# A change to a kernel

A Trainium2 kernel in raw Bass. Each change is traced through the code before it is run; then its result is given, and at the end why.

## The inputs

From the reference program:

~~~python
kernel_name = 'mk_flamingo_gated_d1_seqx_r4_635fb9'
~~~

The reference program's inputs, by name, type and shape:

~~~text
x: float32 [32, 128, 512]
ctx_512: float32 [32, 128, 128]
g_xattn: float32 [1]
g_ffn: float32 [1]
L0_xattn_Wq: float32 [2048, 512]
L0_xattn_w_kc_q: float32 [16, 128, 384]
L0_xattn_w_kc_kv: float32 [16, 128, 128]
L0_xattn_W_qr: float32 [16, 384, 64]
L0_xattn_W_kr: float32 [16, 128, 64]
L0_xattn_Wo: float32 [512, 2048]
L0_ffn_router: float32 [512, 8]
L0_ffn_w_up_gate: float32 [8, 512, 704]
L0_ffn_w_down: float32 [8, 352, 512]
L0_ffn_shared_w_up_gate: float32 [512, 2816]
L0_ffn_shared_w_down: float32 [1408, 512]
~~~

## The kernel

This version passes the check below. Parts that the changes do not touch are left out, as marked.

~~~python
from contextlib import ExitStack
import concourse.bass as bass
from concourse import mybir
F32 = mybir.dt.float32
BF16 = mybir.dt.bfloat16
I32 = mybir.dt.int32
F16 = mybir.dt.float16
ALU = mybir.AluOpType
ACT = mybir.ActivationFunctionType
AX = mybir.AxisListType
P = 128
NB = 32
S = 128
D = 512
KT = D // P
H = 16
R = 64
DQ = 384
NPAIR = H // 2
UPB = 4
NU = NB * UPB
# ... lines 22 to 25 left out
E = 8
I = 352
# ... lines 28 to 33 left out
IW = [P, P, I - 2 * P]
# ... lines 35 to 37 left out
NS = E * TPX
IP = IT * P
TOKEN_MID = NB * S // 2
HI, LO = 0, 1
PASSES = ((HI, HI), (HI, LO), (LO, HI))
FIRST_STEP, LOOP_STEP, LOOPS, LAST_STEP = -24, 16, 5, 135
FFN_FIRST = 98
BODY = 16
def build(nc, x, kv_t, kv_n, gates, Wq, w_qk, W_qr, W_kr, w_kv, Wo_t, router, tables, ident, w_shared, w_expert,
          route_const, token_ids, out):
    ctx = ExitStack()
    with ctx:
        def sem(name):
            return ctx.enter_context(nc.semaphore(name))
# ... lines 52 to 56 left out
        def words(n):
            at = taken[0]
            taken[0] += (n + 7) // 8 * 8
            assert taken[0] <= ARENA, taken[0]
            return arena[:, at:at + n]
        def halves(region):
            return region.bitcast(BF16)
        ident_sb = words(P)
# ... lines 65 to 67 left out
        tanh_sb = words(2)
# ... lines 69 to 82 left out
        M_w = halves(M_region).rearrange("p (l h n) -> p l h n", l=2, h=H)
        BM_region = arena[:, bm_at:taken[0]]
        k_region = words(2 * NPAIR * 512)
# ... lines 86 to 90 left out
        kT = [halves(k_region[:, g * 2048:(g + 1) * 2048]).rearrange("p (l m n) -> p l m n", l=2, m=NPAIR)
              for g in range(2)]
        xT1_region = words(2 * KT * 256)
        xT1 = [halves(xT1_region[:, g * 1024:(g + 1) * 1024]).rearrange("p (l t n) -> p l t n", l=2, t=KT)
               for g in range(2)]
        kvT_region = words(2 * 256)
        kvT = [halves(kvT_region[:, g * 256:(g + 1) * 256]).rearrange("p (l n) -> p l n", l=2) for g in range(2)]
        kvN_region = words(2 * 256)
        kvN = [halves(kvN_region[:, g * 256:(g + 1) * 256]).rearrange("p (l b n) -> p l b n", l=2, b=2)
               for g in range(2)]
        kvT_raw = words(512).rearrange("p (r n) -> p r n", r=2)
        kvN_raw = words(256).rearrange("p (b n) -> p b n", b=2)
        rope_a = words(256)
        rope_b = words(256)
# ... lines 105 to 120 stand in the diff
        xn2_rows = [halves(words(D)).rearrange("p (l n) -> p l n", l=2) for _ in range(2)]
        stats = words(4 * 6).rearrange("p (c n) -> p c n", c=4)
        mean = words(4)
# ... lines 124 to 126 left out
        rstd = words(4)
        newton = words(4)
        work_region = arena[:, work_at:taken[0]]
        stage = words(2 * H * (D // 2 + 32))
        wqk_sb = stage[:, 0:3 * H * P].rearrange("p (t h k) -> p t h k", t=3, h=H)
        wqr_sb = stage[:, 3 * H * P:3 * H * (P + R)].rearrange("p (t h r) -> p t h r", t=3, h=H)
# ... lines 133 to 139 stand in the diff
        assert factor_at + 4 * (D + P) <= taken[0]
        mf_w = halves(arena[:, factor_at:factor_at + 4 * (D + P)]).rearrange("p (s l n) -> p s l n", s=4, l=2)
        wsh_raw = wo_wkv[:, 0:3 * PIECE].rearrange("p (s n) -> p s n", s=3)
        wsh = [halves(stage[:, i * SLICE:(i + 1) * SLICE]).rearrange("p (l n) -> p l n", l=2) for i in range(6)]
        wsh += [halves(k_region[:, i * SLICE:(i + 1) * SLICE]).rearrange("p (l n) -> p l n", l=2) for i in range(5)]
        wx = [halves(BM_region[:, i * XW:(i + 1) * XW]).rearrange("p (l n) -> p l n", l=2) for i in range(2)]
# ... lines 146 to 149 left out
        def reuse(n, r=1):
            at = used[r]
            used[r] += n
            assert used[r] <= spare[r].shape[1], (used, spare[r].shape)
            return spare[r][:, at:at + n]
# ... lines 155 to 180 left out
        score_bank = [bank("score0"), bank("score1")]
        t_bank = bank("t_bank")
        c_bank = bank("c_bank")
        o_bank = [bank("o0"), bank("o1")]
        p_bank = bank("p_bank")
# ... lines 186 to 192 stand in the diff
        xd_bank = [o_bank[0], o_bank[1]]
        x1_d = nc.dram_tensor("x1_d", [NB, S, D], F32, kind="Internal").ap()
        xn2_d = nc.dram_tensor("xn2_d", [NB * S, 2 * D], BF16, kind="Internal").ap()
        y_d = nc.dram_tensor("y_d", [8, S, D], F32, kind="Internal").ap()
        xrow_d = nc.dram_tensor("xrow_d", [E * CAP, D], F32, kind="Internal").ap()
# ... lines 198 to 208 left out
        xln_in, kvt_in, kvn_in = sem("xln_in"), sem("kvt_in"), sem("kvn_in")
        xres_in = [sem("xres_in0"), sem("xres_in1")]
        x1_out = [sem("x1_out0"), sem("x1_out1")]
# ... lines 212 to 218 stand in the diff
        l2_mm, l2_up, xn2_lo = sem("l2_mm"), sem("l2_up"), sem("xn2_lo")
        xn1_hi, xn1_lo = sem("xn1_hi"), sem("xn1_lo")
        xT1_in = [sem("xT1_in0"), sem("xT1_in1")]
        lg_mm, lg_up, xn2_hi = sem("lg_mm"), sem("lg_up"), sem("xn2_hi")
        stat1, stat2 = sem("stat1"), sem("stat2")
        rsqrt_step, xn1_ready, xn2_ready = sem("rsqrt_step"), sem("xn1_ready"), sem("xn2_ready")
# ... lines 225 to 240 left out
        turn_begun, pad_zero = sem("turn_begun"), sem("pad_zero")
# ... lines 242 to 247 left out
        def wait(eng, s, c, per, it):
            if it is None:
                if c > 0:
                    eng.wait_ge(s, c)
            else:
                assert c > 0
                eng.wait_ge(s, it * per + c)
        def at(c, per, it):
            return c if it is None else it * per + c
# ... lines 257 to 264 left out
        def within(i, n):
            return 0 <= i < n
        def head_of(hg, h):
            return 8 * (hg // 2) + 2 * h + hg % 2
# ... lines 269 to 284 left out
        def attention_over(eng):
            for s, c in ((o_mm, NB), (x1_done, NB), (lg_mm, NB), (lg_up, NB), (xn2_ready, NB), (xn2_lo, NB),
                         (ropeN_step, 6 * NG)):
                eng.wait_ge(s, c)
            for p in range(2):
                for s in (x1_out, xn2_out):
                    eng.wait_ge(s[p], 16 * NB // 2)
        @block.sync
# ... lines 293 to 298 stand in the diff
                        wait(sp, ropeT_step, 5 * g, 10, it)
                        sp.dma_start(kvT_raw, kv_t[at(g, 2, it)]).then_inc(kvt_in, 16)
                if m == 5:
                    g = (k + 11) // 8
                    if within(g, NG):
                        wait(sp, ropeN_step, 6 * g, 12, it)
                        sp.dma_start(kvN_raw, kv_n[at(g, 2, it)]).then_inc(kvn_in, 16)
# ... lines 306 to 312 stand in the diff
                        for s in range(2):
                            wait(sp, xn1_lo, 2 * g + s + 1, 4, it)
                            if it is not None:
                                sp.sem_inc(turn_begun, 1)
                            sp.dma_start_transpose(
                                xT1[g % 2].rearrange("p l t n -> p (l t) n")[:, :, s * S:(s + 1) * S],
                                xn1_rows[s].rearrange("p l n -> p (l n)")).then_inc(xT1_in[g % 2], 16)
                if m == 4:
                    g = k // 8 + 3
                    if within(g, NG) and g > 0:
                        wait(sp, xn1_lo, 2 * g, 4, it)
# ... lines 324 to 334 stand in the diff
                        wait(sp, xn2_lo, b + 1, 4, it)
                        sp.dma_start(xn2_b[at(b, 4, it)],
                                     xn2_rows[b % 2].rearrange("p l n -> p (l n)")).then_inc(xn2_out[b % 2], 16)
# ... lines 338 to 345 stand in the diff
            def load_xs(g, it, parts=range(4)):
                for i in parts:
                    sp.dma_start_transpose(xs[g % 2].rearrange("p l t n -> p (l t) n")[:, :, i * S:(i + 1) * S],
                                           xn2_g[at(g, 2, it), i * S:(i + 1) * S]).then_inc(xs_in[g % 2], 16)
            wo_h = Wo_t.rearrange("(h k) n -> h k n", h=H)
            def load_m(h):
                wait(sp, mf_lo, h - 3, 0, None)
                sp.dma_start(mf_ring[:, h % 4, 0:D], wo_h[h]).then_inc(wo_in[h % 4], 16)
                sp.dma_start(mf_ring[:, h % 4, D:], w_kv[h]).then_inc(wo_in[h % 4], 16)
            def load_wsh(n):
                sp.wait_ge(m_mm, H)
                wait(sp, wsh_lo, n - 2, 0, None)
                sp.dma_start(wsh_raw[:, n % 3, :], w_shared[n // 2, :, (n % 2) * PIECE:(n % 2 + 1) * PIECE])\
                    .then_inc(wsh_in[n % 3], 16)
            def load_wx(n, it):
                wait(sp, wx_lo, n - 1, 8, it)
                sp.dma_start(wx_raw[:, n % 2, :], w_x[at(n // 4, 2, it), n % 4]).then_inc(wx_in[n % 2], 16)
# ... lines 363 to 373 left out
            sp.dma_start(ident_sb, ident).then_inc(table_in, 16)
# ... lines 375 to 394 left out
            sp.wait_ge(scored, NU // 2)
# ... lines 396 to 417 left out
            def expert_step(k, it):
# ... lines 419 to 433 left out
                if within(i, NS):
                    wait(sp, xhl, i + 1, 20, it)
                    if it is not None:
                        sp.sem_inc(turn_begun, 1)
# ... lines 438 to 456 left out
            def shared_step(v, it):
# ... lines 458 to 467 left out
                if v >= 34 and m == 5 and g < 8:
                    wait(sp, y_out, 16 * 4 * (g + 2), 128, it)
                    sp.dma_start(y_sb, x1_t[at(g, 2, it)]).then_inc(y_in, 16)
                if m == 0 and 3 <= g < 7:
                    wait(sp, gu_mm, 11 * g, 22, it)
                    if it is not None:
                        sp.sem_inc(turn_begun, 1)
                    load_xs(g + 1, it)
            def store_out(t, c, it):
                wait(sp, comb_2, c + 1, 8, it)
                sp.dma_start(out[at(t, 8, it)], y_sb[:, t % 4, :]).then_inc(y_out, 16)
# ... lines 479 to 484 left out
        def _(pe):
            def step(k, it):
                m = k % 8
                u = k
                if within(u, NU):
                    b, hg = u // 4, u % 4
                    wait(pe, ct_lo, u + 1, 16, it)
                    if hg == 0:
                        wait(pe, x1_done, b - 1, 4, it)
                        if u == 0:
                            pe.wait_ge(m_lo, H)
# ... lines 496 to 529 stand in the diff
                        for n, (a, w) in enumerate(PASSES):
                            for s in range(2):
                                rows = slice(s * R, (s + 1) * R)
                                mm = pe.matmul(score_bank[s][:, i * S:(i + 1) * S], lhsT=qT[g % 2][rows, a, mp, cols],
                                               rhs=kT[g % 2][rows, w, mp, cols], start=(n == 0), stop=(n == 2))
                    mm.then_inc(scored, 1)
                q = k + 12
                if within(q, 8 * NG):
                    g, j = q // 8, q % 8
                    wait(pe, pr_lo, q if q >= 8 else q - 1, 16, it)
                    if q in (0, 1):
                        pe.wait_ge(b_lo, 4 + 4 * q)
                    if q == 1:
                        pe.wait_ge(kr_lo, 1)
                    if j == 0:
                        wait(pe, xT1_in[g % 2], 32 * (g // 2 + 1), 32, it)
                    if j == 1:
                        wait(pe, ropeT_step, 5 * (g + 1), 10, it)
                    for half in range(2):
# ... lines 549 to 551 left out
                        if j % 2 == 0:
                            for n in range(3 * KT):
                                t, (a, w) = n // 3, PASSES[n % 3]
                                mm = pe.matmul(o, lhsT=B_w[:, a, t, cols], rhs=xT1[g % 2][:, w, t, :],
                                               start=(n == 0), stop=(n == 3 * KT - 1))
                        else:
                            for n, (a, w) in enumerate(PASSES):
                                mm = pe.matmul(o, lhsT=Kr_w[:, a, cols], rhs=kvT[g % 2][:, w, :],
                                               start=(n == 0), stop=(n == 2))
                    mm.then_inc(pr_mm, 1)
# ... lines 562 to 565 left out
            def misc_free(b, bl, it):
                for s, c, top in ((l2_up, b, NB), (lg_up, bl, NB)):
                    wait(pe, s, min(c, top) if it is None else c, 4, it)
            def misc(k, it):
                m = k % 8
                c = k // 8
                if m in (4, 5):
                    b = 2 * (c - 1) + m - 4
                    if within(b, NB):
                        wait(pe, xn2_ready, b + 1, 4, it)
                        misc_free(b, 2 * (c - 1), it)
                        ln_transposes(xn2[:, b % 2, :], l2_mm)
                if m in (6, 7):
                    b = 2 * (c - 1) + m - 6
                    if within(b, NB):
                        wait(pe, l2_up, b + 1, 4, it)
                        misc_free(2 * c, b, it)
                        for t in range(KT):
                            mm = pe.matmul(m_bank[:, 0:E], lhsT=xT32[:, b % 2, t * P:(t + 1) * P],
                                           rhs=router_sb[:, t * E:(t + 1) * E], start=(t == 0), stop=(t == KT - 1))
                        mm.then_inc(lg_mm, 1)
            def ln_transposes(rows, done):
                for t in range(KT):
                    mm = pe.transpose(m_bank[:, t * P:(t + 1) * P], rows[:, t * P:(t + 1) * P], ident_sb)
                mm.then_inc(done, 1)
            def fuse_m(h):
# ... lines 592 to 596 left out
                for n, (a, w) in enumerate(PASSES):
                    mm = pe.matmul(o_bank[h % 2][:, :], lhsT=mf_w[:, h % 4, a, D:], rhs=mf_w[:, h % 4, w, 0:D],
                                   start=(n == 0), stop=(n == 2))
                mm.then_inc(m_mm, 1)
            for half in range(2):
                for h in range(8):
                    if h % 4 == 0:
                        pe.wait_ge(wa_in[2 * half + h // 4], 32)
                    for t in range(3):
                        mm = pe.matmul(ab_bank[half][:, h * R:(h + 1) * R], lhsT=wqk_sb[:, t, 8 * half + h, :],
# ... lines 607 to 611 left out
            for n in range(8):
# ... lines 613 to 620 left out
                for h in range(8):
                    for i, (a, w) in enumerate(PASSES):
                        mm = pe.matmul(ab_bank[(n + 2) % 4][:, h * R:(h + 1) * R],
# ... lines 624 to 627 left out
            def gate_up(v, it):
# ... lines 629 to 634 left out
                for c in range(2):
                    dst = (gate_bank, up_bank)[c][v % 2]
                    for n in range(3 * KT):
                        t, (a, w) = n // 3, PASSES[n % 3]
                        col = t * 2 * P + c * P
                        mm = pe.matmul(dst[:, :], lhsT=wsh[m][:, a, col:col + P], rhs=xs[g % 2][:, w, t, :],
                                       start=(n == 0), stop=(n == 3 * KT - 1))
                mm.then_inc(gu_mm, 1)
            def down(v, it):
# ... lines 644 to 647 left out
                for t in range(4):
                    for n, (a, w) in enumerate(PASSES):
                        mm = pe.matmul(acc_bank[t][:, :], lhsT=hsh[v % 2][:, a, t * P:(t + 1) * P],
# ... lines 651 to 667 left out
            for v in range(22):
# ... lines 669 to 676 left out
                if v == 14:
                    pe.wait_ge(h_mul, 13)
                    pe.wait_ge(onehots, 8)
                    for n in range(2 * NB):
                        mm = pe.matmul(gate_bank[0][:, 0:NS], lhsT=low_is[:, n // NB, n % NB, :],
                                       rhs=high_is[:, n // NB, n % NB, :], start=(n == 0), stop=(n == 2 * NB - 1))
                    mm.then_inc(slots_mm, 1)
# ... lines 684 to 697 left out
            def expert_gate_up(i, it):
# ... lines 699 to 703 left out
                for c, (banks, done) in enumerate(((gate_bank, xgate_mm), (up_bank, xup_mm))):
                    for n in range(3 * KT):
                        t, (a, w) = n // 3, PASSES[n % 3]
                        col = t * 2 * I + c * I
                        mm = pe.matmul(banks[i % 2][:, 0:I], lhsT=xgT[i % 4][:, a, t, :],
                                       rhs=wx[e % 2][:, w, col:col + I], start=(n == 0), stop=(n == 3 * KT - 1))
                    mm.then_inc(done, 1)
            def expert_down(i, it):
# ... lines 712 to 714 left out
                for j in range(IT):
                    for n, (a, w) in enumerate(PASSES):
                        col = KT * 2 * I + j * D
                        mm = pe.matmul(xd_bank[i % 2][:, :], lhsT=hxT[i % 4][0:IW[j], a, j, :],
                                       rhs=wx[e % 2][0:IW[j], w, col:col + D], start=(j == 0 and n == 0),
                                       stop=(j == IT - 1 and n == 2))
                mm.then_inc(xd_mm, 1)
# ... lines 722 to 732 left out
            for v in range(23, 89):
                shared_step(v)
        @block.scalar
# ... lines 736 to 760 stand in the diff
                        act.copy(M_w[:, HI, h, :], o_bank[h % 2][:, :]).then_inc(m_hi, 1)
                    for h in (2 * (k + 12) + 4, 2 * (k + 12) + 5):
                        if h < H:
                            upper_mf(h)
                c = k // 8
                if m == 2 and within(c + 2, NG):
                    g = c + 2
                    wait(act, xT1_in[(g - 1) % 2], 32 * ((g - 1) // 2 + 1), 32, it)
                    for s in range(2):
                        wait(act, xn1_ready, 2 * g + s + 1, 4, it)
                        act.copy(xn1_rows[s][:, HI, :], x_ln[:, s, :]).then_inc(xn1_hi, 1)
                if m in (4, 5):
                    b = 2 * (c - 1) + m - 4
                    if within(b, NB):
                        wait(act, xn2_ready, b + 1, 4, it)
                        wait(act, xn2_out[b % 2], 16 * (b // 2), 32, it)
                        act.copy(xn2_rows[b % 2][:, HI, :], xn2[:, b % 2, :]).then_inc(xn2_hi, 1)
                        wait(act, l2_mm, b + 1, 4, it)
                        act.copy(xT32[:, b % 2, :], m_bank[:, :]).then_inc(l2_up, 1)
                if m in (6, 7):
                    b = 2 * (c - 1) + m - 6
                    if within(b, NB):
                        wait(act, lg_mm, b + 1, 4, it)
# ... lines 784 to 791 stand in the diff
                act.copy(mf_w[:, h % 4, HI, :], mf_ring[:, h % 4, :]).then_inc(mf_hi, 1)
            def upper_piece(q, it):
                if within(q, 8 * NG):
                    wait(act, pr_mm, q + 1, 16, it)
                    g, j = q // 8, q % 8
                    jp = slice(2 * (j // 2), 2 * (j // 2) + 2)
                    dst = (qT, kT)[j % 2][g % 2]
                    if q == 9:
                        act.wait_ge(b_mm, 4)
                    act.copy(dst[:, HI, jp, :],
                             piece_bank(q)[:, :].rearrange("p (m n) -> p m n", m=2)).then_inc(pr_hi, 1)
            def split_wsh(n):
                act.wait_ge(wsh_in[n % 3], 16 * (n // 3 + 1))
                act.copy(wsh[n // 2][:, HI, (n % 2) * PIECE:(n % 2 + 1) * PIECE], wsh_raw[:, n % 3, :])\
                    .then_inc(wsh_hi, 1)
            def split_wx(n, it):
# ... lines 808 to 811 left out
                act.copy(wx[e % 2][:, HI, r * XPIECE:(r + 1) * XPIECE], wx_raw[:, n % 2, :]).then_inc(wx_hi, 1)
# ... lines 813 to 816 left out
            def upper_wq(h):
                if h % 4 == 0:
                    act.wait_ge(wq_in[h // 4], 16)
                act.copy(Wq_w[h // 8][:, HI, h % 8, :], Wq_sb[:, h, :]).then_inc(wq_hi, 1)
# ... lines 821 to 837 left out
            act.copy(Kr_w[:, HI, :], kr_stage).then_inc(kr_hi, 1)
            act.wait_ge(const_in, 64)
            act.activation(tanh_sb, gate_sb, ACT.Tanh).then_inc(tanh_done, 1)
# ... lines 841 to 851 left out
            for v in range(1, 22):
                if v == 4:
                    act.wait_ge(ranked, 1)
                    act.copy(rt_rank, gate_bank[0][:, 0:N8])
                    act.copy(rt_count, gate_bank[0][:, N8:2 * N8]).then_inc(rank_up, 1)
# ... lines 857 to 861 left out
                if v == 3:
                    act.wait_ge(gap_done, 1)
                    act.activation(rt_exp, rt_gap, ACT.Exp).then_inc(exp_done, 1)
# ... lines 865 to 868 left out
            def expert_step(k, it):
# ... lines 870 to 876 left out
                if within(i, NS):
                    wait(act, xd_mm, i + 1, 20, it)
                    wait(act, xo_out[i % 4], 16 * (i // 4), 80, it)
                    act.copy(xo[:, i % 4, :], xd_bank[i % 2][:, :]).then_inc(xo_up, 1)
# ... lines 881 to 889 left out
        def _(dve):
            def lower(dst, src, hi):
                return dve.tensor_tensor(dst, src, hi, ALU.subtract)
            def step(k, it):
                m = k % 8
                c = k // 8
                g2, g1 = c - 1, c + 2
                def links(*which):
# ... lines 898 to 904 stand in the diff
                links(*((1, 2) if m == 0 else (10, 11)))
                if k % 4 == 3 and within(k // 4, NB):
                    b = k // 4
                    wait(dve, o_mm, b + 1, 4, it)
# ... lines 909 to 932 stand in the diff
                    wait(dve, pr_hi, q + 1, 16, it)
                    g, j = q // 8, q % 8
                    jp = slice(2 * (j // 2), 2 * (j // 2) + 2)
                    dst = (qT, kT)[j % 2][g % 2]
                    lower(dst[:, LO, jp, :], piece_bank(q)[:, :].rearrange("p (m n) -> p m n", m=2),
                          dst[:, HI, jp, :]).then_inc(pr_lo, 1)
                if m == 2 and within(c + 2, NG):
                    for s in range(2):
                        wait(dve, xn1_hi, 2 * (c + 2) + s + 1, 4, it)
                        lower(xn1_rows[s][:, LO, :], x_ln[:, s, :], xn1_rows[s][:, HI, :]).then_inc(xn1_lo, 1)
# ... lines 943 to 945 left out
                if -12 <= k < -4:
                    for h in (2 * (k + 12), 2 * (k + 12) + 1):
                        dve.wait_ge(m_hi, h + 1)
                        lower(M_w[:, LO, h, :], o_bank[h % 2][:, :], M_w[:, HI, h, :]).then_inc(m_lo, 1)
# ... lines 950 to 961 stand in the diff
                v, y, n = var_eps[:, cols], rstd[:, cols], newton[:, cols]
                m_e, m_o, q_e, q_o = (stats[:, cols, f] for f in (1, 4, 2, 5))
                mu, dif = mean[:, cols], mean_dif[:, cols]
                if i == 1:
                    if has2:
                        wait(dve, stat2, 2 * g2 + 2, 4, it)
                    if has1:
                        wait(dve, stat1, 2 * g1 + 2, 4, it)
                    dve.tensor_tensor(mu, m_e, m_o, ALU.add)
                    dve.tensor_tensor(dif, m_e, m_o, ALU.subtract)
                    dve.tensor_tensor(v, q_e, q_o, ALU.add).then_inc(rsqrt_step, 1)
                    return
                wait(dve, rsqrt_step, RSQRT_OPS * g1 + i - 1, 2 * RSQRT_OPS, it)
                if i == 2:
                    dve.tensor_scalar(mu, mu, 0.5, None, ALU.mult)
# ... lines 977 to 990 left out
                elif i % 4 == 0:
                    ins = dve.tensor_scalar(n, n, -0.5, 1.5, ALU.mult, ALU.add)
                else:
                    ins = dve.tensor_tensor(y, y, n, ALU.mult)
                ins.then_inc(rsqrt_step, 1)
            def norms(g2, g1, it):
                if within(g2, NG) or within(g1, NG):
                    wait(dve, rsqrt_step, RSQRT_OPS * (g1 + 1), 2 * RSQRT_OPS, it)
                if within(g1, NG):
                    for s in range(2):
                        dve.tensor_scalar(x_ln[:, s, :], x_ln[:, s, :], mean[:, 2 + s:3 + s],
                                          rstd[:, 2 + s:3 + s], ALU.subtract, ALU.mult).then_inc(xn1_ready, 1)
                if within(g2, NG):
                    for s in range(2):
# ... lines 1005 to 1011 stand in the diff
                lower(A_w[:, LO, 8 * half:8 * half + 8, :].rearrange("p h r -> p (h r)"), ab_bank[half][:, :],
                      A_w[:, HI, 8 * half:8 * half + 8, :].rearrange("p h r -> p (h r)")).then_inc(a_lo, 1)
            def lower_wq(h):
                dve.wait_ge(wq_hi, h + 1)
                lower(Wq_w[h // 8][:, LO, h % 8, :], Wq_sb[:, h, :], Wq_w[h // 8][:, HI, h % 8, :])\
                    .then_inc(wq_lo[0], 1)
            def lower_b(n):
                dve.wait_ge(b_hi, n + 1)
                cols = slice((n // KT) * 512, (n // KT + 1) * 512)
                lower(B_w[:, LO, n % KT, cols], ab_bank[(n + 2) % 4][:, :], B_w[:, HI, n % KT, cols]).then_inc(b_lo, 1)
# ... lines 1022 to 1033 left out
            lower(Kr_w[:, LO, :], kr_stage, Kr_w[:, HI, :]).then_inc(kr_lo, 1)
# ... lines 1035 to 1037 left out
            def hidden(v, it):
                wait(dve, silu_done, v + 1, 22, it)
                dve.tensor_tensor(h32[v % 2], silu[v % 2], up_bank[v % 2][:, :], ALU.mult).then_inc(h_mul, 1)
                wait(dve, h_mul, v + 1, 22, it)
                dve.tensor_copy(hsh[v % 2][:, HI, :], h32[v % 2]).then_inc(h_hi, 1)
                wait(dve, h_hi, v + 1, 22, it)
                lower(hsh[v % 2][:, LO, :], h32[v % 2], hsh[v % 2][:, HI, :]).then_inc(h_lo, 1)
            def add_shared(g, it):
                if g < 7:
                    wait(dve, acc_mm, g + 1, 2, it)
                wait(dve, y_in, 16 * (g + 1 if it is None and g < 2 else g + 3), 32, it)
                for t in range(4):
# ... lines 1050 to 1052 left out
                    dve.scalar_tensor_tensor(out=y_sb[:, t, :], in0=acc_bank[t][:, :], scalar=tanh_sb[:, 1:2],
                                             in1=y_sb[:, t, :], op0=ALU.mult, op1=ALU.add).then_inc(y_done, 1)
            def add_experts(t, it):
# ... lines 1056 to 1061 left out
                for c, done in enumerate((comb_1, comb_2)):
                    dve.scalar_tensor_tensor(out=y_sb[:, i, :], in0=r_sb[:, 2 * i + c, :],
                                             scalar=weight_now[:, 2 * i + c:2 * i + c + 1], in1=y_sb[:, i, :],
                                             op0=ALU.mult, op1=ALU.add).then_inc(done, 1)
# ... lines 1066 to 1140 left out
            def lower_wsh(n):
                dve.wait_ge(wsh_hi, n + 1)
                cols = slice((n % 2) * PIECE, (n % 2 + 1) * PIECE)
                lower(wsh[n // 2][:, LO, cols], wsh_raw[:, n % 3, :], wsh[n // 2][:, HI, cols]).then_inc(wsh_lo, 1)
# ... lines 1145 to 1148 left out
            for v in range(2, 22):
# ... lines 1150 to 1165 left out
                if v == 13:
                    dve.wait_ge(slots_mm, 1)
                    dve.tensor_scalar(slot_tokens, gate_bank[0][:, 0:NS], float(TOKEN_MID), None,
                                      ALU.add).then_inc(slots_up, 1)
            add_shared(1, None)
            def expert_step(k, it):
                if within(k, NS):
                    wait(dve, xsilu, k + 1, 20, it)
                    wait(dve, xup_mm, k + 1, 20, it)
                    dve.tensor_tensor(h32[k % 2][:, 0:I], silu[k % 2][:, 0:I], up_bank[k % 2][:, 0:I],
                                      ALU.mult).then_inc(xmul, 1)
                    wait(dve, xmul, k + 1, 20, it)
                    wait(dve, hxT_in[(k - 2) % 4], 16 * ((k - 2) // 4 + 1), 80, it)
                    dve.tensor_copy(h_rows[k % 2][:, HI, 0:I], h32[k % 2][:, 0:I]).then_inc(xhh, 1)
                    wait(dve, xhh, k + 1, 20, it)
                    lower(h_rows[k % 2][:, LO, 0:I], h32[k % 2][:, 0:I], h_rows[k % 2][:, HI, 0:I]).then_inc(xhl, 1)
# ... lines 1182 to 1199 left out
        def _(pool):
# ... lines 1201 to 1203 left out
            def step(k, it):
                m = k % 8
                c = k // 8
# ... lines 1207 to 1213 stand in the diff
                                       rden[:, u % 4, :].unsqueeze(2).broadcast_to([P, 4, S]),
                                       ALU.mult).then_inc(normed, 1)
                if m in (4, 5):
                    b = 2 * (c - 1) + m - 4
                    if within(b, NB):
                        wait(pool, xn2_hi, b + 1, 4, it)
                        pool.tensor_tensor(xn2_rows[b % 2][:, LO, :], xn2[:, b % 2, :], xn2_rows[b % 2][:, HI, :],
                                           ALU.subtract).then_inc(xn2_lo, 1)
# ... lines 1222 to 1237 left out
                if m == 4 and within((k + 4) // 8, NG):
# ... lines 1239 to 1247 left out
                    link(pool.tensor_tensor(a, kvN_raw, both(2), ALU.mult), 1)
                    link(pool.tensor_tensor(b[:, :, 0:hf], kvN_raw[:, :, hf:P],
                                            tab[:, 3, 0:hf].unsqueeze(1).broadcast_to([P, 2, hf]), ALU.mult), 2)
                    link(pool.tensor_tensor(b[:, :, hf:P], kvN_raw[:, :, 0:hf],
                                            tab[:, 3, hf:P].unsqueeze(1).broadcast_to([P, 2, hf]), ALU.mult), 3)
# ... lines 1253 to 1260 stand in the diff
                                   ALU.subtract).then_inc(mf_lo, 1)
            def lower_wsh(n):
                pool.wait_ge(wsh_hi, n + 1)
                cols = slice((n % 2) * PIECE, (n % 2 + 1) * PIECE)
                pool.tensor_tensor(wsh[n // 2][:, LO, cols], wsh_raw[:, n % 3, :], wsh[n // 2][:, HI, cols],
                                   ALU.subtract).then_inc(wsh_lo, 1)
# ... lines 1267 to 1271 left out
            for h in range(1, H, 2):
                pool.wait_ge(wq_hi, h + 1)
                pool.tensor_tensor(Wq_w[h // 8][:, LO, h % 8, :], Wq_sb[:, h, :], Wq_w[h // 8][:, HI, h % 8, :],
                                   ALU.subtract).then_inc(wq_lo[1], 1)
# ... lines 1276 to 1279 left out
            def wait_first(s, c, per, it, i):
                wait(pool, s, c, per, it)
                if it is not None:
                    pool.tensor_tensor(waited[:, i:i + 1], one, one, ALU.add)
            attention_over(pool)
            def lower_wx(n, it):
                e, cols = n // 4, slice((n % 4) * XPIECE, (n % 4 + 1) * XPIECE)
                wait(pool, wx_hi, n + 1, 8, it)
                pool.tensor_tensor(wx[e % 2][:, LO, cols], wx_raw[:, n % 2, :], wx[e % 2][:, HI, cols],
                                   ALU.subtract).then_inc(wx_lo, 1)
# ... lines 1290 to 1384 left out
~~~

## The check

Each version is built for the chip and then run in the instruction-level simulator with its race detector on. The run must end, and the outputs must be finite and agree with the reference within bounds. A version can fail by a data race, a semaphore race, a deadlock, NaN or inf, wrong values, a read of memory that it has not written, or a refusal by the build. The simulator fills memory that was never written with NaN and refuses most reads of bytes that still belong to an earlier tile. The race detector takes semaphore waits and drains, with what follows from them, as order. Queue order serves between TensorE's matmuls and transposes, except in the row-tile case below; on another engine it does not order a compute instruction's write after an earlier compute instruction's read, whatever the distance. It also counts as data races, when nothing orders them, two engines on one PSUM bank and 32-partition quadrant, reads included; two matmuls from different row tiles of one tiling mode into one bank and quadrant; and two Pool instructions in which different Q7 cores both read or both write the same 16 partitions, the cores being counted from each operand's start partition. A wait on an engine's compute instruction covers its earlier compute instructions. Most reads of SBUF or PSUM bytes last written under another tensor's name are refused, padding included.

## Change 1, to the kernel above

~~~diff
--- before.py
+++ after.py
@@ -105,16 +105,17 @@
         prob_region = words(4 * 512)
         prob = prob_region.rearrange("p (u h n) -> p u h n", u=4, h=4)
         kr_at = taken[0]
-        pT_region = words(512)
-        pT = halves(pT_region).rearrange("p (l n) -> p l n", l=2)
-        cT_region = words(512)
-        cT = halves(cT_region).rearrange("p (l h n) -> p l h n", l=2, h=4)
+        cT_region = [words(512) for _ in range(2)]
+        cT = [halves(r).rearrange("p (l h n) -> p l h n", l=2, h=4) for r in cT_region]
+        share = [halves(k_region[:, 4096 + i * 512:4608 + i * 512]).rearrange("p (l n) -> p l n", l=2) for i in range(2)]
+        pT = [halves(k_region[:, 5120 + i * 512:5632 + i * 512]).rearrange("p (l n) -> p l n", l=2) for i in range(4)]
         neg_max = words(16).rearrange("p (u h) -> p u h", u=4)
         den = words(16).rearrange("p (u h) -> p u h", u=4)
         rden = words(16).rearrange("p (u h) -> p u h", u=4)
         x_ln = words(2 * D).rearrange("p (b n) -> p b n", b=2)
         xn1_rows = [halves(words(D)).rearrange("p (l n) -> p l n", l=2) for _ in range(2)]
-        x1 = words(2 * D).rearrange("p (b n) -> p b n", b=2)
+        x1_region = words(2 * D)
+        x1 = [r[:, i * D:(i + 1) * D] for r in (x1_region, k_region[:, 7168:8192]) for i in range(2)]
         factor_at = taken[0]
         xn2 = words(2 * D).rearrange("p (b n) -> p b n", b=2)
         xT32 = words(2 * D).rearrange("p (b n) -> p b n", b=2)
@@ -133,7 +134,7 @@
         Wq_sb = M_region.rearrange("p (h d) -> p h d", h=H)
         A_w = halves(prob_region[:, 0:H * R]).rearrange("p (l h r) -> p l h r", l=2, h=H)
         Wq_w = [halves(r).rearrange("p (l h d) -> p l h d", l=2, h=H // 2) for r in (k_region[:, 4096:], stage[:, 0:4096])]
-        assert pT_region.shape == cT_region.shape
+        assert cT_region[0].shape == cT_region[1].shape
         kr_stage = arena[:, kr_at:kr_at + H * R]
         wo_wkv = words(4 * (D + P))
         mf_ring = wo_wkv.rearrange("p (s n) -> p s n", s=4)
@@ -186,7 +187,8 @@
         m_bank = bank("m_bank")
         ab_bank = [score_bank[0], score_bank[1], o_bank[0], o_bank[1]]
         def piece_bank(q):
-            return score_bank[1] if q % 2 == 1 and q < 8 else p_bank
+            return score_bank[1] if q % 2 == 1 and q < 6 else p_bank
+        ctx_bank = [c_bank, t_bank]
         acc_bank = [o_bank[0], o_bank[1], t_bank, c_bank]
         gate_bank = [score_bank[0], p_bank]
         up_bank = [score_bank[1], m_bank]
@@ -212,7 +214,7 @@
         xn2_out = [sem("xn2_out0"), sem("xn2_out1")]
         scored, maxed, exped, inverted, normed = (sem("scored"), sem("maxed"), sem("exped"), sem("inverted"),
                                                   sem("normed"))
-        pt_mm, pt_hi, pt_lo = sem("pt_mm"), sem("pt_hi"), sem("pt_lo")
+        share_hi, share_lo, pT_in = sem("share_hi"), sem("share_lo"), [sem(f"pT_in{i}") for i in range(4)]
         ct_mm, ct_hi, ct_lo = sem("ct_mm"), sem("ct_hi"), sem("ct_lo")
         o_mm, x1_done = sem("o_mm"), sem("x1_done")
         pr_mm, pr_hi, pr_lo = sem("pr_mm"), sem("pr_hi"), sem("pr_lo")
@@ -293,6 +295,13 @@
         def _(sp):
             def step(k, it):
                 m = k % 8
+                u = k + 3
+                if within(u, NU):
+                    wait(sp, share_lo, u + 1, 16, it)
+                    if it is not None:
+                        sp.sem_inc(turn_begun, 1)
+                    sp.dma_start_transpose(pT[u % 4].rearrange("p l (h n) -> p (l h) n", h=4),
+                                           share[u % 2].rearrange("p l n -> p (l n)")).then_inc(pT_in[u % 4], 16)
                 if m == 1:
                     g = (k + 23) // 8
                     if within(g, NG):
@@ -306,7 +315,7 @@
                 if k % 4 == 0 and within(k // 4 - 1, NB):
                     b = k // 4 - 1
                     wait(sp, x1_done, b + 1, 4, it)
-                    sp.dma_start(x1_d[at(b, 4, it)], x1[:, b % 2, :]).then_inc(x1_out[b % 2], 16)
+                    sp.dma_start(x1_d[at(b, 4, it)], x1[b % 4]).then_inc(x1_out[b % 2], 16)
                 if m == 3:
                     g = k // 8 + 2
                     if within(g, NG):
@@ -324,11 +333,11 @@
                         sp.dma_start(x_ln, x_g[at(g, 2, it)]).then_inc(xln_in, 16)
                 if m == 2:
                     g = k // 8 - 1
-                    for b in (2 * g + 2, 2 * g + 3):
+                    for b in (2 * g + 4, 2 * g + 5):
                         if within(b, NB):
-                            wait(sp, x1_out[b % 2], 16 * (b // 2), 32, it)
-                            wait(sp, xn2_ready, b - 1, 4, it)
-                            sp.dma_start(x1[:, b % 2, :], x[at(b, 4, it)]).then_inc(xres_in[b % 2], 16)
+                            wait(sp, x1_out[b % 2], 16 * (b // 2 - 1), 32, it)
+                            wait(sp, xn2_ready, b - 3, 4, it)
+                            sp.dma_start(x1[b % 4], x[at(b, 4, it)]).then_inc(xres_in[b % 2], 16)
                 if m in (6, 7):
                     b = 2 * (k // 8 - 1) + m - 6
                     if within(b, NB):
@@ -338,8 +347,8 @@
                 if -12 <= k < -8:
                     load_m(2 * (k + 12) + 8)
                     load_m(2 * (k + 12) + 9)
-                if it is None and within(k - FFN_FIRST + 1, 12):
-                    load_wsh(k - FFN_FIRST + 1)
+                if it is None and (k - FFN_FIRST) % 2 == 1 and within((k - FFN_FIRST + 1) // 2, 12):
+                    load_wsh((k - FFN_FIRST + 1) // 2)
             x_g = x.rearrange("(g b) s d -> g s b d", b=2)
             xn2_b = xn2_d.rearrange("(b s) n -> b s n", b=NB)
             xn2_g = xn2_d.rearrange("(g r) n -> g r n", g=8)
@@ -496,34 +505,27 @@
                     n = 0
                     for h in range(4):
                         for a, w in PASSES:
-                            mm = pe.matmul(o_bank[b % 2][:, :], lhsT=cT[:, a, h, :], rhs=M_w[:, w, head_of(hg, h), :],
+                            mm = pe.matmul(o_bank[b % 2][:, :], lhsT=cT[u % 2][:, a, h, :], rhs=M_w[:, w, head_of(hg, h), :],
                                            start=(hg == 0 and n == 0), stop=(hg == 3 and n == 11))
                             n += 1
                     if hg == 3:
                         mm.then_inc(o_mm, 1)
-                u = k + 1
+                u = k + 2
                 if within(u, NU):
                     g, b = u // 8, u // 4
-                    wait(pe, pt_lo, u + 1, 16, it)
-                    wait(pe, ct_lo, u, 16, it)
+                    wait(pe, pT_in[u % 4], 16 * (u // 4 + 1), 64, it)
+                    wait(pe, ct_lo, u - 1, 16, it)
                     if u % 8 == 0:
                         wait(pe, ropeN_step, 6 * (g + 1), 12, it)
                     for n, (a, w) in enumerate(PASSES):
-                        mm = pe.matmul(c_bank[:, :], lhsT=kvN[g % 2][:, a, b % 2, :], rhs=pT[:, w, :],
+                        mm = pe.matmul(ctx_bank[u % 2][:, :], lhsT=kvN[g % 2][:, a, b % 2, :], rhs=pT[u % 4][:, w, :],
                                        start=(n == 0), stop=(n == 2))
                     mm.then_inc(ct_mm, 1)
-                u = k + 2
-                if within(u, NU):
-                    wait(pe, normed, u + 1, 16, it)
-                    wait(pe, pt_lo, u, 16, it)
-                    for h in range(4):
-                        mm = pe.transpose(t_bank[:, h * S:(h + 1) * S], prob[:, u % 4, h, :], ident_sb)
-                    mm.then_inc(pt_mm, 1)
-                u = k + 4
+                u = k + 6
                 if within(u, NU) and u % 2 == 0:
                     g, b, hg = u // 8, u // 4, u % 4
                     wait(pe, exped, u, 16, it)
-                    wait(pe, pr_lo, 8 if u == 0 else 8 * g + 2 * hg + 4, 16, it)
+                    wait(pe, pr_lo, 6 if u == 0 else 8 * g + 2 * hg + 4, 16, it)
                     cols = slice((b % 2) * S, (b % 2 + 1) * S)
                     for i in range(4):
                         mp = 2 * hg + i
@@ -736,25 +738,21 @@
         def _(act):
             def step(k, it):
                 m = k % 8
-                u = k + 1
+                u = k + 4
+                if within(u, NU):
+                    wait(act, normed, u + 1, 16, it)
+                    wait(act, pT_in[(u - 2) % 4], 16 * ((u - 2) // 4 + 1), 64, it)
+                    act.copy(share[u % 2][:, HI, :], prob[:, u % 4].rearrange("p h n -> p (h n)"))\
+                        .then_inc(share_hi, 1)
+                if k % 2 == 1:
+                    exps(k + 6, it)
+                u = k + 2
                 if within(u, NU):
                     wait(act, ct_mm, u + 1, 16, it)
-                    act.copy(cT[:, HI].rearrange("p h n -> p (h n)"), c_bank[:, :]).then_inc(ct_hi, 1)
-                u = k + 2
-                if within(u, NU):
-                    wait(act, pt_mm, u + 1, 16, it)
-                    act.copy(pT[:, HI, :], t_bank[:, :]).then_inc(pt_hi, 1)
-                if k % 2 == 1:
-                    upper_piece(k + 12, it)
-                u = k + 4
-                if within(u, NU):
-                    wait(act, maxed, u + 1, 16, it)
-                    for h in range(4):
-                        mm = act.activation(prob[:, u % 4, h, :], score_bank[u % 2][:, h * S:(h + 1) * S], ACT.Exp,
-                                            bias=neg_max[:, u % 4, h:h + 1], accum_out=den[:, u % 4, h:h + 1])
-                    mm.then_inc(exped, 1)
+                    act.copy(cT[u % 2][:, HI].rearrange("p h n -> p (h n)"), ctx_bank[u % 2][:, :]).then_inc(ct_hi, 1)
                 if k % 2 == 0:
-                    upper_piece(k + 12, it)
+                    exps(k + 6, it)
+                upper_piece(k + 12, it)
                 if -12 <= k < -4:
                     for h in (2 * (k + 12), 2 * (k + 12) + 1):
                         act.wait_ge(m_mm, h + 1)
@@ -784,8 +782,15 @@
                         act.copy(logits[:, b, :] if it is None else logits[:, bass.ds(at(b, 4, it), 1), :],
                                  m_bank[:, 0:E] if it is None else
                                  m_bank[:, 0:E].rearrange("p (o e) -> p o e", o=1)).then_inc(lg_up, 1)
-                if it is None and within(k - FFN_FIRST, 12):
-                    split_wsh(k - FFN_FIRST)
+                if it is None and (k - FFN_FIRST) % 2 == 0 and within((k - FFN_FIRST) // 2, 12):
+                    split_wsh((k - FFN_FIRST) // 2)
+            def exps(u, it):
+                if within(u, NU):
+                    wait(act, maxed, u + 1, 16, it)
+                    for h in range(4):
+                        mm = act.activation(prob[:, u % 4, h, :], score_bank[u % 2][:, h * S:(h + 1) * S], ACT.Exp,
+                                            bias=neg_max[:, u % 4, h:h + 1], accum_out=den[:, u % 4, h:h + 1])
+                    mm.then_inc(exped, 1)
             def upper_mf(h):
                 act.wait_ge(wo_in[h % 4], 32 * (h // 4 + 1))
                 wait(act, m_mm, h - 3, 0, None)
@@ -898,7 +903,7 @@
                     if m in (0, 1) and (within(g2, NG) or within(g1, NG)):
                         for i in which:
                             rsqrt_link(i, g2, g1, it)
-                u = k + 3
+                u = k + 5
                 if within(u, NU):
                     wait(dve, exped, u + 1, 16, it)
                     dve.reciprocal(rden[:, u % 4, :], den[:, u % 4, :]).then_inc(inverted, 1)
@@ -909,24 +914,19 @@
                     wait(dve, xres_in[b % 2], 16 * (b // 2 + 1), 32, it)
                     if b == 0:
                         dve.wait_ge(tanh_done, 1)
-                    dve.scalar_tensor_tensor(out=x1[:, b % 2, :], in0=o_bank[b % 2][:, :], scalar=tanh_sb[:, 0:1],
-                                             in1=x1[:, b % 2, :], op0=ALU.mult, op1=ALU.add).then_inc(x1_done, 1)
-                u = k + 1
+                    dve.scalar_tensor_tensor(out=x1[b % 4], in0=o_bank[b % 2][:, :], scalar=tanh_sb[:, 0:1],
+                                             in1=x1[b % 4], op0=ALU.mult, op1=ALU.add).then_inc(x1_done, 1)
+                if k % 2 == 1:
+                    row_max(k + 6, it)
+                u = k + 2
                 if within(u, NU):
                     wait(dve, ct_hi, u + 1, 16, it)
-                    lower(cT[:, LO].rearrange("p h n -> p (h n)"), c_bank[:, :],
-                          cT[:, HI].rearrange("p h n -> p (h n)")).then_inc(ct_lo, 1)
+                    lower(cT[u % 2][:, LO].rearrange("p h n -> p (h n)"), ctx_bank[u % 2][:, :],
+                          cT[u % 2][:, HI].rearrange("p h n -> p (h n)")).then_inc(ct_lo, 1)
                 links(*((3, 4) if m == 0 else (12, 13)))
-                u = k + 2
-                if within(u, NU):
-                    wait(dve, pt_hi, u + 1, 16, it)
-                    lower(pT[:, LO, :], t_bank[:, :], pT[:, HI, :]).then_inc(pt_lo, 1)
+                if k % 2 == 0:
+                    row_max(k + 6, it)
                 links(*((5,) if m == 0 else (14,)))
-                u = k + 4
-                if within(u, NU):
-                    wait(dve, scored, u // 2 + 1, 8, it)
-                    dve.tensor_reduce(neg_max[:, u % 4, :], score_bank[u % 2][:, :].rearrange("p (h n) -> p h n", h=4),
-                                      AX.X, ALU.max, negate=True).then_inc(maxed, 1)
                 links(*((6, 7) if m == 0 else (15, 16)))
                 q = k + 12
                 if within(q, 8 * NG):
@@ -950,12 +950,17 @@
                 if k % 4 == 3 and within(k // 4, NB):
                     b = k // 4
                     wait(dve, x1_done, b + 1, 4, it)
-                    dve.bn_stats(stats[:, b % 2, :], x1[:, b % 2, :]).then_inc(stat2, 1)
+                    dve.bn_stats(stats[:, b % 2, :], x1[b % 4]).then_inc(stat2, 1)
                 if m == 6 and within(c + 3, NG):
                     g = c + 3
                     wait(dve, xln_in, 16 * (g + 1), 32, it)
                     for s in range(2):
                         dve.bn_stats(stats[:, 2 + s, :], x_ln[:, s, :]).then_inc(stat1, 1)
+            def row_max(u, it):
+                if within(u, NU):
+                    wait(dve, scored, u // 2 + 1, 8, it)
+                    dve.tensor_reduce(neg_max[:, u % 4, :], score_bank[u % 2][:, :].rearrange("p (h n) -> p h n", h=4),
+                                      AX.X, ALU.max, negate=True).then_inc(maxed, 1)
             def rsqrt_link(i, g2, g1, it):
                 has2, has1 = within(g2, NG), within(g1, NG)
                 cols = slice(0 if has2 else 2, 4 if has1 else 2)
@@ -1005,7 +1010,7 @@
                         b = 2 * g2 + s
                         wait(dve, xn2_lo, b - 1, 4, it)
                         wait(dve, l2_mm, b - 1, 4, it)
-                        dve.tensor_scalar(xn2[:, s, :], x1[:, s, :], mean[:, s:s + 1], rstd[:, s:s + 1],
+                        dve.tensor_scalar(xn2[:, s, :], x1[b % 4], mean[:, s:s + 1], rstd[:, s:s + 1],
                                           ALU.subtract, ALU.mult).then_inc(xn2_ready, 1)
             def lower_a(half):
                 dve.wait_ge(a_hi, half + 1)
@@ -1207,7 +1212,12 @@
                 if -12 <= k < -6:
                     lower_mf(2 * (k + 12) + 4)
                     lower_mf(2 * (k + 12) + 5)
-                u = k + 3
+                u = k + 4
+                if within(u, NU):
+                    wait(pool, share_hi, u + 1, 16, it)
+                    pool.tensor_tensor(share[u % 2][:, LO, :], prob[:, u % 4].rearrange("p h n -> p (h n)"),
+                                       share[u % 2][:, HI, :], ALU.subtract).then_inc(share_lo, 1)
+                u = k + 5
                 if within(u, NU):
                     wait(pool, inverted, u + 1, 16, it)
                     pool.tensor_tensor(prob[:, u % 4], prob[:, u % 4],
@@ -1253,8 +1263,8 @@
                     link(pool.tensor_tensor(kvN[g % 2][:, HI], a, b, ALU.add), 4)
                     link(pool.tensor_tensor(a, a, b, ALU.add), 5)
                     link(pool.tensor_tensor(kvN[g % 2][:, LO], a, kvN[g % 2][:, HI], ALU.subtract), 6)
-                if it is None and within(k - FFN_FIRST, 12):
-                    lower_wsh(k - FFN_FIRST)
+                if it is None and (k - FFN_FIRST) % 2 == 0 and within((k - FFN_FIRST) // 2, 12):
+                    lower_wsh((k - FFN_FIRST) // 2)
             def lower_mf(h):
                 pool.wait_ge(mf_hi, h + 1)
                 pool.tensor_tensor(mf_w[:, h % 4, LO, :], mf_ring[:, h % 4, :], mf_w[:, h % 4, HI, :],
~~~

### Trace

1. The diff, hunk by hunk.
 - Arena: `pT_region` goes. `cT` becomes two 512-word slots. `share` (2 slots), `pT` (4 slots) and `x1[2:4]` lie in `k_region[4096:8192]`.
 - An assert is renamed.
 - `piece_bank` sends odd q to `score_bank[1]` only for q < 6. `ctx_bank = [c_bank, t_bank]`.
 - Semaphores: `pt_*` go; `share_hi`, `share_lo` and `pT_in[4]` come.
 - SP: a DMA transpose from share to pT at u = k+3; x1 store and load use `b % 4`; `load_wsh` runs every second step.
 - PE: context matmul at u = k+2, PE transposes gone, scores at k+6 with `pr_lo` 6 for u == 0.
 - ACT: share copy at k+4, exps at k+6, cT copy at k+2, `split_wsh` every second step.
 - DVE: reciprocal at k+5, `row_max` at k+6, cT lower at k+2, x1 indices.
 - Pool: share lower at k+4, normalisation at k+5, `lower_wsh` every second step.

2. Space. The old work area held 512 + 512 words for pT and cT, the new one 2 x 512 for cT; x1_region stays 1024. `k_region` is 2*8*512 = 8192 words. kT takes 0..4095, share 4096..5119, pT 5120..7167 and x1[2:4] 7168..8191. Nothing overlaps and nothing grows.

3. Do the first share writes hit live `Wq_w[0]` at `k_region[4096:]`? The PE's q = 1 waits `b_lo` 8, so all the B products precede it. Share[0] is written at ACT step -4 after `normed` 1, which follows exped, maxed and scored, and scored follows `pr_lo` 6. x1[2] is loaded at SP k = 2, after the `share_lo` waits. Closed by that chain.

4. Share ring. ACT at k writes share[u%2], u = k+4, after `pT_in[(u - 2) % 4]` at 16*((u-2)//4+1). For u = 4 that is pT_in[2] >= 16, the transpose of unit 2, which read the same slot after Pool's lower. One DMA per unit adds 16; four units per slot in a 16-step turn give 64, as the wait says. The Trainium skill's DMA page takes the full 16 as landed. Closed.

5. prob ring. `exps(k + 6)` rewrites prob[(k+6)%4], last read for unit k+2 by ACT and Pool. The same ACT step has already waited for pT_in of unit k+2, which follows `share_lo`. Closed there, for odd and even k.

6. pT ring. The transpose of u overwrites unit u-4. `share_lo` u+1 follows ACT step u-4, and ACT step u-5 had waited `ct_mm` for unit u-3. The matmul of u-4 is therefore complete.

7. cT and context banks. PE step k runs the output product for k, then the context matmul for k+2; ACT writes cT[(k+2)%2] after that `ct_mm`, so cT of unit k is finished with. The bank of unit k+2 was last read for unit k, and `ct_lo` >= k+1 covers it. The kr_stage bytes under cT are read before `kr_lo`, which q = 1 waits for. Closed.

8. Score banks. Scores at even u wait `exped` u, meaning unit u-1 at ACT step k-1. For u = 0, k = -6, the wait is `pr_lo` 6. It covers pieces 0..5: heads mp 0..3 come from j 0..3, and `score_bank[1]` held q = 1, 3, 5. Closed for scores.

9. Now the pieces. `return score_bank[1] if q % 2 == 1 and q < 6 else p_bank`. The banks of q = 0..8 are p, s1, p, s1, p, s1, p, p, p. Is each bank free before its next matmul? The guard is unchanged: `wait(pe, pr_lo, q if q >= 8 else q - 1, 16, it)`.
 - q = 5: pr_lo >= 4 covers q = 3 in s1.
 - q = 6: pr_lo >= 5 covers q = 4 in p_bank.
 - q = 7: pr_lo >= 6 covers q = 0..5. The previous user of p_bank is q = 6, whose lower makes pr_lo 7. One short.
 - q = 8: pr_lo >= 8, enough.

10. Does another PE wait cover q = 6 before q = 7? q = 7 runs at k = -5. There u = k+6 = 1 is odd, so no scores; u = k+2 = -3 is out of range; j = 7 takes neither the xT1_in nor the ropeT wait. At k = -6 the scores wait only pr_lo 6. The fusion steps wait on lower products too: DVE at step k lowers M for h = 2(k+12) and the next, after its q lower. ACT at step k needs m_mm for the same h, which matches PE fusing those h at step k. At k = -6 that is h = 12, 13; reusing `o_bank` needs the lowers of h = 10, 11, done in DVE step -7, before DVE's q = 6. The PE call site and `fuse_m`'s waits are left out, so this placement is read from the consumers. On that reading nothing covers q = 6.

11. What meets what: ACT's `act.copy(dst[:, HI, jp, :], piece_bank(q)...)` and DVE's `lower(... piece_bank(q) ...)` for q = 6 read p_bank on all partitions. The q = 7 matmuls start in the same bank with only pr_lo 6 seen. The Trainium skill's PSUM page describes simultaneous TensorE write and ACT or DVE read of one bank and quadrant as a collision. Here they share the bytes as well. The old code put q = 7 in score_bank[1], where q-1 was right.

12. x1 ring: b = 4 loads into x1[0] at k = 10, waiting x1_out[0] 16 and xn2_ready 1; both belong to b = 0. Stores, statistics and norms all use b % 4. Closed.

13. wsh pace: load n at k = 97+2n, split and lower at 98+2n, n to 11, last at k = 120. Slot n%3 is guarded by wsh_lo n-2. These pieces lie in `stage`. Later pieces reach `k_region` after attention; their call sites are left out, and `attention_over` includes o_mm and x1_out.

14. Progress: reciprocal k+5 needs exps at step k-1; share k+4 needs normalisation at step k-1; SP k+3 needs share of step k-1; PE k+2 needs pT_in from SP step k-1. No cycle appears.

15. Forecast: rings, counts and space hold. The q = 7 matmul into p_bank against the reads of q = 6 lacks its wait in the prologue, independent of data. The race detector should report it early. The remaining doubt is an unseen fusion wait that might cover it.

Verdict before the run: it fails with a data race (chance of passing: 10 in 100).

### Result

The version failed with a data race.

~~~text
PsumBankConflict: PSUM bank conflict (core 0): Activation READ(p_bank) and the earlier PE WRITE(p_bank) both use PSUM bank 6, partitions 0-31, and nothing orders them: the earlier instruction is PE instruction #426 and engine Activation is only synchronized with PE instructions through #414.
Prior Instruction I-2046 :  PE Matmult out=[dt.float32@p_bank_set+256:[[512, 128], [1, 256]]] in=[dt.bfloat16@arena_set+58912:[[106400, 128], [1, 256]], dt.bfloat16@arena_set+46496:[[106400, 128], [1, 128]]] start_tensor_calc=False stop_tensor_calc=True tile_size=(128, 128) tile_position=(0, 0)  update:S[pr_mm]++1
Current Instruction I-13575 : ACT TensorCopy wait:S[pr_mm]>=7 out=[dt.bfloat16@arena_set+48160:[[106400, 128], [1, 512]]] in=[dt.float32@p_bank_set:[[512, 128], [1, 512]]]  update:S[pr_hi]++1
~~~

## Trying a fix

Steps 9 to 11 found this: PE #426 belongs to q = 7, ACT's `pr_mm`>=7 read to q = 6, both in `p_bank`; PE must wait `pr_lo` 7. The patch also has SP wait for the previous load on `xres_in[b % 2]` before it issues load b.

~~~diff
--- before.py
+++ after.py
@@ -337,4 +337,5 @@
                         if within(b, NB):
                             wait(sp, x1_out[b % 2], 16 * (b // 2 - 1), 32, it)
+                            wait(sp, xres_in[b % 2], 16 * (b // 2), 32, it)
                             wait(sp, xn2_ready, b - 3, 4, it)
                             sp.dma_start(x1[b % 4], x[at(b, 4, it)]).then_inc(xres_in[b % 2], 16)
@@ -539,5 +540,5 @@
                 if within(q, 8 * NG):
                     g, j = q // 8, q % 8
-                    wait(pe, pr_lo, q if q >= 8 else q - 1, 16, it)
+                    wait(pe, pr_lo, q if q >= 7 else q - 1, 16, it)
                     if q in (0, 1):
                         pe.wait_ge(b_lo, 4 + 4 * q)
~~~

At q = 7 the PE now follows DVE's lower of q = 6, which needs nothing from PE step -5, so no cycle arises. Each `xres_in` increment follows the counted ones: load b waits 16*(b//2), already issued eight steps earlier, and four blocks a turn give 32. No space or semaphore is added. The remaining risk is another fault in the deeper pipeline or in a left-out line, such as a count in the loop. Chance of passing: 77 in 100.

The patched version passed the check.

The run confirms the patched version under the check, not on a chip. `q >= 7` cures the reported conflict and gives up the overlap of q = 7 with the reads of q = 6. No run tested the `xres_in` wait alone. The SP step is printed whole. SP loads b = 4 at k = 10 after `x1_out[0]` 16 and `xn2_ready` 1, which both belong to b = 0. DVE waits for b = 2 with `xres_in[0]` 32 only at k = 11. An increment that a wait does not count is safe when it is ordered after that wait or after the counted increments. Four semaphores would be another way to keep the increments of loads b and b + 2 apart.

## Why change 1 failed

The rule that decides is the check's: two engines on one PSUM bank and quadrant need an order, reads included. Before the change, q = 7 went to `score_bank[1]`, whose last user was q = 5, so the count q - 1 was right for it. The alternation of banks protected these lines.

The Trainium skill's PSUM page describes the same overlap on the chip as `PSUM_COLLISION` with wrong read data. The new product can also overwrite q = 6 before it is copied, so a chip can be harmed, depending on timing (not run).

The trace in hindsight. The forecast before the first run was right. Step 9 decided it, and steps 10 and 11 hold in their conclusion.

Step 10 rested on the left-out `fuse_m` call site. It tested h = 12, 13, the heads of k = -6, while q = 7 runs at k = -5. The message settles the doubt for the copy: nothing covers that read. The 12 PE instructions from #414 to #426 fit six for q = 7 and six for two heads, likely issued before it; which heads is not shown.

Step 12 closed the x1 ring without weighing the count of `xres_in`, although load b + 2 is now issued before DVE's wait for b. No run reported a fault there. Step 13 also left later call sites open; the pass of the patched version settles that for the check only.

To carry over. When a change moves a piece to another PSUM bank, list the bank of every piece in order and recompute, for each, the count that its last user in that bank requires. A guard tuned to alternating banks is one short once two neighbours share one.
